# A change to a kernel

A Trainium2 kernel in raw Bass for eight cores. Each change is traced through the code before it is run; then its result is given, and at the end why.

## The kernel

This version passes the check below. Parts that the changes do not touch are left out, as marked.

~~~python
import numpy as np
import ml_dtypes
from contextlib import ExitStack
import concourse.bass as bass
import concourse.mybir as mybir
from concourse.bass_utils import run_bass_kernel_spmd
F32 = mybir.dt.float32
BF16 = mybir.dt.bfloat16
AF = mybir.ActivationFunctionType
ALU = mybir.AluOpType
AX = mybir.AxisListType
S = 2048
E = 2048
NH = 16
NKV = 4
NGH = 12
INTER = 5632
NIC = INTER // 128
NEC = E // 128
NTT = S // 128
NG = 4
EPS_LN = 1e-5
EPS_RMS = 1e-6
INV_SQRT_D = float(1.0 / np.sqrt(128.0))
BMARGIN2 = 0.012
KB = 1024
NSLOT = 6
PIECE = 2048
P_K, P_Q, P_R, P_F = 0, 4, 20, 26
F_HALF = 2 * INTER // 128
P_F1 = P_F + 90
N_PIECE = P_F1 + F_HALF
NKU = 8
NCF = 1 + 1 + 3 + 12 + 2 * NIC
NQK = NKU + 32
NUNIT = NQK + 12
NPAIR = NQK // 2
NSTEP = NIC
NROW = NIC // 2
PRODUCTS = ("A11", "S1", "S2", "S5", "A22", "S7", "S6")
DOWN = ("M5", "M3", "M7", "M1", "M6", "M2", "M4")
DOWN_A = {"M5": 0, "M7": 1, "M1": 2, "M6": 3, "M2": 4}
DOWN_B = {"M3": 0, "M7": 1, "M1": 2, "M6": 3, "M4": 4}
DOWN_S = {"M3": 0, "M7": 1, "M6": 2, "M4": 3}
NPC = 6
NHP = 11
NSB = 5
NROW_PIECES = NIC // 4
DCOLS = NIC * 512
NGO = 4
NXW = 8
AHEAD = 5
NOS = 8
NVS = 8
VLAG = 3
NQUAD = 16 * (1 + 2 + 3 + 4)
VSUM_G = 2
def _ap(h, off, dims):
    return bass.AP(h, off, dims)
def group_of(p):
    return (1, 0, 2, 3)[p]
def quads_before(p, h):
    return 16 * sum(group_of(pp) + 1 for pp in range(p)) + h * (group_of(p) + 1)
def vector_summed(g, i):
    return g >= VSUM_G and i < g
def vector_quads_before(p, h):
    return sum(16 * group_of(pp) for pp in range(p) if group_of(pp) >= VSUM_G) + (
        h * group_of(p) if group_of(p) >= VSUM_G else 0)
def vector_heads_before(p, h):
    return sum(16 for pp in range(p) if group_of(pp) >= VSUM_G) + (
        h if group_of(p) >= VSUM_G else 0)
def vector_read(k):
    for p in range(NG):
        n = 16 * (group_of(p) + 1)
        if k < n:
            h, i = divmod(k, group_of(p) + 1)
            return vector_quads_before(p, h) + i if vector_summed(group_of(p), i) else None
        k -= n
def fill_range(p, q):
    if p == 0:
        return 0, 0
    n = 16 * (group_of(p) + 1)
    return 64 * q // n, 64 * (q + 1) // n
def fill_tile(p, q):
    a, b = fill_range(p, q)
    return 16 * (p - 1) + b // 4 - 1 if b > a and b % 4 == 0 else None
def chunks(j):
    return 4 if j < NPC - 1 else 2
def last_pair(j):
    return min(2 * j + 1, NHP - 1)
def down_a(d, k, j):
    return NPC * (5 * d + DOWN_A[DOWN[k]]) + j
def down_b(d, k, hp):
    return NHP * (5 * d + DOWN_B[DOWN[k]]) + hp
def down_s(d, k, hp):
    return NHP * (4 * d + DOWN_S[DOWN[k]]) + hp
def b22_slot(d, j):
    return j + 3 * (d % 2)
def b22_loads(d):
    return 2 * (d // 2) + 1 + d % 2
def b11_slot(j):
    return (6, 7, 8, 0, 1, 2)[j]
def b11_loads(d, j):
    return 2 * (d // 2) + (1 if j < 3 else 2)
def output_tile(n):
    d, r = n // 16, n % 16
    s = d % 2
    if r < 4:
        return d // 2, r, s + 2
    if r < 8:
        return d // 2, r, s + 2
    t, own = (r - 8) // 2, (r - 8) % 2
    return d // 2, (t if own else 4 + t), s
def build_program():
    nc = bass.Bass("TRN2", target_bir_lowering=False)
    def dram(name, shape, dt, kind="ExternalInput"):
        return nc.dram_tensor(name, shape, dt, kind=kind)
    x_h = dram("x", [S, E], F32)
    wv_h = dram("wv", [4, 128, PIECE], F32)
    wk_h = dram("wk", [NKV, 128, PIECE], F32)
    wq_h = dram("wq", [NH, 128, PIECE], F32)
    wr_h = dram("wr", [6, 128, PIECE], F32)
    wg_h = dram("wg", [NIC, 128, PIECE], F32)
    wu_h = dram("wu", [NIC, 128, PIECE], F32)
    wd_h = dram("wd", [4, 128, DCOLS], F32)
    wo_h = dram("wo", [16, 128, PIECE], F32)
    cf_h = dram("cf", [128, NCF], F32)
    downs_h = dram("downs_r", [1, E], F32)
    cb_h = dram("cb", [128, 4 * 128], BF16)
    cosf_h = dram("cosf", [128, S], F32)
    sinf_h = dram("sinf", [128, S], F32)
    y_h = dram("y", [S, E], F32, "ExternalOutput")
    spk_h = dram("sp_k", [NKV, 128, S], BF16, "Internal")
    spv_h = dram("sp_v", [128, NTT * 512], BF16, "Internal")
    sprk_h = dram("sp_rk", [3, 128, S], BF16, "Internal")
    sprq_h = dram("sp_rq", [3, 128, S], BF16, "Internal")
    sprqu_h = dram("sp_rqu", [128, S], BF16, "Internal")
    sprks_h = dram("sp_rks", [128, S], BF16, "Internal")
    spq_h = dram("sp_q", [NG, NH, 128, 512], BF16, "Internal")
    spg_h = dram("sp_g", [S, E], BF16, "Internal")
    spo_h = dram("sp_o", [16, 128, PIECE], BF16, "Internal")
    wdb_h = dram("wd_b", [4, 128, DCOLS], BF16, "Internal")
    bst_h = dram("b_st", [4, 6], F32, "Internal")
    xnh_h = dram("sp_xn", [128, NEC * 1024], BF16, "Internal")
    mst_h = dram("m_st", [4, 20], F32, "Internal")
    with ExitStack() as L0:
        sbuf = lambda n, sh, dt: L0.enter_context(nc.sbuf_tensor(n, sh, dt))
        sem = lambda n: L0.enter_context(nc.semaphore(n))
        cb = sbuf("c_b", [128, 4 * 128], BF16)
        ident, onesm, blkm, tri = (cb[:, i * 128:(i + 1) * 128] for i in range(4))
        cf = sbuf("c_f", [128, NCF], F32)
        qnw, knw, gs_cols = cf[:, 0:1], cf[:, 1:2], cf[:, 2:5]
        gates_c, ups_c = cf[:, 17:17 + NIC], cf[:, 17 + NIC:17 + 2 * NIC]
        qnw_eff = sbuf("c_qnweff", [128, 1], F32)
        gs_half = sbuf("c_gshalf", [128, 1], F32)
        gsb = sbuf("c_gsb", [128, 12], F32)
        actcst = sbuf("c_actcst", [128, 8], F32)
        lnst = sbuf("st_ln", [128, 4 * 32], F32)
        maxq2 = sbuf("st_maxq2", [128, 64], F32)
        mst = sbuf("st_m", [128, 20], F32)
        mrb = sbuf("st_mrb", [128, 80], F32)
        kv2 = sbuf("st_kv2", [128, 8], F32)
        kvm = sbuf("st_kvm", [128, 4], F32)
        rst = sbuf("st_r", [128, 12], F32)
        rm = sbuf("st_rm", [128, 6], F32)
        rbc = sbuf("st_rbc", [128, 24], F32)
        rb12 = sbuf("st_rb12", [128, 12], F32)
        bneg = sbuf("st_bneg", [128, 64], F32)
        for i, v in enumerate((EPS_LN, EPS_RMS, 1e-30, BMARGIN2)):
            nc.const_aps.register(F32, v, actcst[:, i:i + 1])
        abase = (nc.sbuf_base + 31) // 32 * 32
        arena = sbuf("arena", [128, 204 * KB // 2], BF16)
        at = lambda n, kb, sh, dt: nc.alloc_sbuf_tensor_at(n, sh, dt, offset=abase + kb * KB)
        xn = at("xn", 0, [128, NEC * S], BF16)
        ring = at("ring", 64, [128, NSLOT * PIECE], BF16)
        hfm2 = at("hfm2", 132, [128, 20 * 1024], BF16)
        sg = at("sg", 88, [128, 2 * 1024], F32)
        downs_b = at("downs_b", 88, [128, 2 * 512], F32)
        xs1 = at("xs1", 104, [128, 3 * 4096], BF16)
        xs2 = at("xs2", 176, [128, 2 * 4096], BF16)
        snap = at("snap", 128, [128, 2 * 512], F32)
        snap1 = at("snap1", 172, [128, 512], F32)
        snap2 = at("snap2", 202, [128, 512], F32)
        w52 = [at("w52_0", 192, [128, 2048], BF16), at("w52_1", 96, [128, 2048], BF16)]
        w67 = [at("w67_0", 196, [128, 2048], BF16), at("w67_1", 100, [128, 2048], BF16)]
        w1 = [at("w1_0", 200, [128, 1024], BF16), at("w1_1", 174, [128, 1024], BF16)]
        aring = at("aring", 64, [128, 3 * 2048], BF16)
        bring = at("bring", 80, [128, 4 * 1024], BF16)
        gout = at("gout", 92, [128, NGO * 512], BF16)
        c11 = at("c11", 96, [128, 4 * 512], F32)
        c22 = [at("c22_0", 128, [128, 2 * 512], F32), at("c22_1", 172, [128, 2 * 512], F32)]
        c12 = at("c12", 184, [128, 2 * 512], F32)
        bres = [at(f"bres{i}", (76, 104, 108, 112, 116, 120, 124, 176, 180)[i], [128, PIECE], BF16)
                for i in range(9)]
        bstr = at("bstr", 192, [128, NSB * 1024], BF16)
        c21 = at("c21", 202, [128, 512], F32)
        xt = at("xt", 88, [128, 4 * E], F32)
# ... lines 198 to 226 left out
        with ExitStack() as PA:
            tp = PA.enter_context(nc.psum_tensor("tp", [128, 2 * E], BF16))
            vps = PA.enter_context(nc.psum_tensor("vps", [128, 2 * 512], F32))
        with ExitStack() as PB:
            ups = PB.enter_context(nc.psum_tensor("u_ps", [128, 2 * 1024], F32))
            sps = PB.enter_context(nc.psum_tensor("u_sum", [128, 1024], F32))
            rps = PB.enter_context(nc.psum_tensor("u_rot", [128, 1024], F32))
        with ExitStack() as PC:
            fps = PC.enter_context(nc.psum_tensor("f_ps", [128, 4096], F32))
        with ExitStack() as PD:
            dps = PD.enter_context(nc.psum_tensor("d_ps", [128, 4096], F32))
        with ExitStack() as PE_:
            sc = PE_.enter_context(nc.psum_tensor("sc", [128, 4 * 512], F32))
            ops = PE_.enter_context(nc.psum_tensor("o_ps", [128, 2 * 512], F32))
            sms = PE_.enter_context(nc.psum_tensor("sm_ps", [128, 512], F32))
            wps = PE_.enter_context(nc.psum_tensor("w_ps", [128, 512], F32))
        with ExitStack() as PF:
            fin = PF.enter_context(nc.psum_tensor("fin", [128, 4096], F32))
# ... lines 245 to 268 left out
        def ring_ap(i, a, n):
            o = (i % NSLOT) * PIECE + a
            return ring[:, o:o + n]
        def piece_loaded(eng, i):
            skipped = 1 if i >= P_F1 and i % NSLOT in (0, 1) else 0
            eng.wait_ge(ringL[i % NSLOT], 16 * (i // NSLOT + 1 - skipped))
        def piece_source(i):
            if i < P_Q:
                return wk_h, i - P_K
            if i < P_R:
                return wq_h, i - P_Q
            if i < P_F:
                return wr_h, i - P_R
            j = i - (P_F if i < P_F1 else P_F1)
            return (wg_h, wu_h)[j // 2 % 2], j // 4 + NROW * (j % 2)
        def piece_used(eng, i):
            if i < P_F:
                eng.wait_ge(uM, 2 * (i + 1))
            else:
                half = 0 if i < P_F1 else 1
                j = i - (P_F1 if half else P_F)
                eng.wait_ge(fP, 7 * (NSTEP * half + j // 2) + 5)
        def o_slot(i):
            return (i % NOS) * PIECE
        def o_loaded(eng, i):
            eng.wait_ge(oL[i % NOS], 16 * (i // NOS + 1))
        def o_used(eng, i):
            ge, hq = i // 4, i % 4
            if ge >= 12 and ge < 15:
                eng.wait_ge((oT if hq == 3 else oW), (4 if hq == 3 else 12) * ge + 4 * (hq % 3) + 4)
            elif hq == 3:
                eng.wait_ge(oT, 4 * (ge + 1))
            else:
                eng.wait_ge(oW, 3 * (4 * ge + 3) + hq + 1)
        def unit(u):
            if u < NKU:
                return "k", u // 2, u % 2
            if u < NQK:
                return "q", (u - NKU) // 2, u % 2
            return "r", (u - NQK) // 2, u % 2
        def value_slot(t):
            o = t % 4 * 512
            return vst[t % NVS // 4][:, o:o + 512]
        def hidden_home(ic):
            if ic < 8:
                return xn, ic * S + 1024, S
            if ic < NROW:
                return xn, 8 * S + (ic - 8) * 1024, 1024
            j = ic - NROW
            if j < 20:
                return hfm2, j * 1024, 1024
            return xn, 8 * S + (j - 20 + 14) * 1024, 1024
        def hidden(ic, a, n):
            t, o, _ = hidden_home(ic)
            return t[:, o + a:o + a + n]
        def hidden_block(t, i, j):
            h, o, stride = hidden_home(NROW * i + 4 * j)
            return _ap(h, o + 512 * t, [[h.shape[1], 128], [stride, chunks(j)], [1, 512]])
        def b11_home(j):
            h, o, stride = hidden_home(NROW + 4 * j)
            return h, o
        def down_tokens(d, k, hp, c, t):
            j, cc = hp // 2, hp % 2 * 2 + c
            if DOWN[k] == "M3":
                return hidden(2 * hp + c, t * 128, 128)
            if DOWN[k] == "M4":
                return hidden(NROW + 2 * hp + c, 512 + t * 128, 128)
            o = down_a(d, k, j) % 3 * 2048 + cc * 512 + t * 128
            return aring[:, o:o + 128]
        def b11_rows(d, hp, n):
            j, cc = hp // 2, hp % 2 * 2
            if d % 2:
                h, o = b11_home(j)
                return _ap(h, o + cc * 1024, [[h.shape[1], 128], [1024, n], [1, 512]])
            return _ap(bres[b11_slot(j)], cc * 512, [[PIECE, 128], [512, n], [1, 512]])
        def b22_rows(d, hp, n):
            return _ap(bres[b22_slot(d, hp // 2)], hp % 2 * 1024, [[PIECE, 128], [512, n], [1, 512]])
        def stream_rows(d, k, hp, n):
            return _ap(bstr, down_s(d, k, hp) % NSB * 1024,
                       [[NSB * 1024, 128], [512, n], [1, 512]])
# ... lines 349 to 360 left out
        def down_bank(d, k, t):
            b = 4 * ((d + k) % 2) + t
            return dps[:, b * 512:(b + 1) * 512]
        def down_pair_used(eng, d, k, hp):
            q = 7 * d + k
            if hp < NHP - 1:
                eng.wait_ge(fD, 10 * q + hp + 1)
            else:
                eng.wait_ge(dT, 4 * (q + 1))
        def b22_loaded(eng, d, j):
            eng.wait_ge(bresL[b22_slot(d, j)], 16 * b22_loads(d))
        def b11_loaded(eng, d, j):
            if d % 2:
                eng.wait_ge(b11L[j], 16 * (d // 2 + 1))
            else:
                eng.wait_ge(bresL[b11_slot(j)], 16 * b11_loads(d, j))
        def stream_loaded(eng, d, k, hp):
            n = down_s(d, k, hp)
            eng.wait_ge(sL[n % NSB], 16 * (n // NSB + 1))
        def c22_tile(t):
            return c22[t // 2][:, t % 2 * 512:(t % 2 + 1) * 512]
        def c11_tile(t):
            return c11[:, t * 512:(t + 1) * 512]
        def keys(kv, j):
            o = (2 * kv + j // 8) * 2048 + j % 8 * 128
            return kvt[:, o:o + 128]
        def values(kv, j):
            o = j // 2 * 2048 + 1024 + j % 2 * 512 + kv * 128
            return kvt[:, o:o + 128]
        def gate_slot(s):
            return gws[s // 4][:, s % 4 * 512:(s % 4 + 1) * 512]
        def step_pieces(n):
            half, m = n // NSTEP, n % NSTEP
            i = (P_F, P_F1)[half] + 2 * m
            return i, i + 1
        def step_set(n):
            return n % 2
        def xsum(i):
            return (xs1, xs1, xs1, xs2, xs2)[i][:, (0, 1, 2, 0, 1)[i] * 4096:
                                                ((0, 1, 2, 0, 1)[i] + 1) * 4096]
# ... lines 401 to 411 left out
        def product_tokens(k, ec):
            name = PRODUCTS[k]
            if name == "S2":
                return xn[:, ec * S:ec * S + 512]
            if name == "S5":
                return xn[:, ec * S + 512:ec * S + 1024]
            i = {"S1": 0, "A11": 1, "A22": 2, "S6": 3, "S7": 4}[name]
            return xsum(i)[:, ec * 512:(ec + 1) * 512]
        def kv_of(h):
            return h // 4
        def load_q(eng, p, half):
            eng.dma_start(
                out=qg[half][:, :],
                in_=_ap(spq_h, (group_of(p) * NH + 8 * half) * 128 * 512,
                        [[512, 128], [128 * 512, 8], [1, 512]]),
            ).then_inc(qL[half], 16)
# ... lines 428 to 443 left out
        with nc.Block("main") as block:
            @block.gpsimd
            def _(gpsimd):
                def load_wv(i):
                    gpsimd.dma_start(
                        out=wvs[:, i * PIECE:(i + 1) * PIECE],
                        in_=_ap(wv_h, i * 128 * PIECE, [[PIECE, 128], [1, PIECE]]),
                    ).then_inc(wvL[i], 16)
                def load_piece(i):
                    src, j = piece_source(i)
                    gpsimd.dma_start(
                        out=ring_ap(i, 0, PIECE),
                        in_=_ap(src, j * 128 * PIECE, [[PIECE, 128], [1, PIECE]]),
                    ).then_inc(ringL[i % NSLOT], 16)
# ... lines 458 to 463 left out
                def cast_down(n):
                    o = n // NROW_PIECES * 128 * DCOLS + n % NROW_PIECES * PIECE
                    gpsimd.dma_start(
                        out=_ap(wdb_h, o, [[DCOLS, 128], [1, PIECE]]),
                        in_=_ap(wd_h, o, [[DCOLS, 128], [1, PIECE]]),
                    ).then_inc(wC, 16)
                def cast_output(n):
                    o = n * 128 * PIECE
                    gpsimd.dma_start(
                        out=_ap(spo_h, o, [[PIECE, 128], [1, PIECE]]),
                        in_=_ap(wo_h, o, [[PIECE, 128], [1, PIECE]]),
                    ).then_inc(oC, 16)
                def down_source(d, i, h, j):
                    o = (d % 2 + 2 * h) * 128 * DCOLS + (NROW * i + 4 * j) * 512
                    return _ap(wdb_h, o, [[DCOLS, 128], [512, chunks(j)], [1, 512]])
# ... lines 479 to 575 left out
            def _(sync):
                def store_v(t):
                    sync.wait_ge(vE, t + 1)
                    sync.dma_start(
                        out=_ap(spv_h, t * 512, [[NTT * 512, 128], [1, 512]]),
                        in_=value_slot(t),
                    ).then_inc(vS[t % NVS], 16)
                def load_x(t):
                    sync.dma_start(
                        out=xt[:, (t % 4) * E:(t % 4 + 1) * E],
                        in_=_ap(x_h, t * 128 * E, [[E, 128], [1, E]]),
                    ).then_inc(xL[t % 4], 16)
# ... lines 588 to 649 left out
                def store_g(n):
                    hh, t, e = output_tile(n)
                    sync.wait_ge(gE, n + 1)
                    sync.dma_start(
                        out=_ap(spg_h, (hh * 8 + t) * 128 * E + e * 512, [[E, 128], [1, 512]]),
                        in_=gout[:, (n % NGO) * 512:(n % NGO + 1) * 512],
                    ).then_inc(gS[n % NGO], 16)
                def load_downs(d):
                    if d % 2 == 0:
                        sync.wait_ge(fH, NIC * (d // 2 + 1))
                    else:
                        sync.wait_ge(dO, 16 * d)
                    sync.dma_start(
                        out=downs_b[:, :],
                        in_=_ap(downs_h, d % 2 * 512, [[0, 128], [1024, 2], [1, 512]])
                    ).then_inc(iD, 16)
                def load_x_quadrant(out, t, e):
                    sync.dma_start(
                        out=out,
                        in_=_ap(xnh_h, 8 * e * 1024 + 512 * t,
                                [[NEC * 1024, 128], [1024, 8], [1, 512]]),
                    ).then_inc(xnL, 16)
# ... lines 672 to 681 left out
                def load_keys():
                    for kv in range(NKV):
                        sync.dma_start(
                            out=_ap(kvt, 2 * kv * 2048, [[8 * 2048, 128], [2048, 2], [1, 1024]]),
                            in_=_ap(spk_h, kv * 128 * S, [[S, 128], [1024, 2], [1, 1024]]),
                        ).then_inc(kL, 16)
# ... lines 688 to 737 left out
                for p in range(NG):
                    n = group_of(p) + 1
                    for q in range(16 * n):
# ... lines 741 to 748 left out
                        i = fill_tile(p, q)
                        if i is not None:
                            store_y(i)
                for i in range(48, 64):
# ... lines 753 to 756 left out
            def _(tensor):
# ... lines 758 to 810 left out
                def norm_relation(v):
                    po = (v % 2) * 1024
                    tensor.wait_ge(uSq, v + 1)
                    tensor.wait_ge(uX, NPAIR + v - NQK)
                    for q in range(2):
                        mm = tensor.matmul(
                            rps[:, q * 512:(q + 1) * 512], blkm,
                            usq[:, po + q * 512:po + (q + 1) * 512], start=True, stop=True)
                    mm.then_inc(uNS, 1)
# ... lines 820 to 921 left out
                    for d in (2 * half, 2 * half + 1):
                        for k in range(7):
                            down_product(d, k)
                def scores(p, h, i, k):
                    kv = kv_of(h)
                    g = group_of(p)
                    cols = [128 * c if i == g else 0 for c in range(4)]
                    outs = []
                    for c in range(4):
                        o0 = c * 512 + (cols[c] if c % 2 == 0 else 0)
                        outs.append(sc[:, o0:o0 + 512 - cols[c]])
                    def banks_free(a):
                        if k == 0:
                            tensor.wait_ge(dV, 60 + 12 + 2 * a + 2)
                        else:
                            tensor.wait_ge(eEx, 2 * (k - 1) + a + 1)
                    def pair_relation(c):
                        a = c % 2
                        kc = h * 1024 + (2 * i + c // 2) * 128
                        tensor.matmul(
                            outs[c], rks[64 * a:64 * a + 64, kc:kc + 128],
                            rqs[p % 2][64 * a:64 * a + 64, h * 512 + cols[c]:(h + 1) * 512],
                            start=True, stop=False)
                    def strip_relation(c):
                        kc = (h - 4) * 512 + i * 128
                        mm = tensor.matmul(
                            outs[c], rkn[32 * c:32 * c + 32, kc:kc + 128],
                            rqn[p % 2][32 * c:32 * c + 32, (h - 4) * 512 + cols[c]:(h - 3) * 512],
                            start=(c >= 2), stop=(c < 2))
                        if c == 1:
                            mm.then_inc(eC, 1)
                    def product(c):
                        j = 4 * i + c
                        strip = 4 <= h < NGH
                        mm = tensor.matmul(
                            outs[c],
                            keys(kv, j),
                            qg[h // 8][:, h % 8 * 512 + cols[c]:(h % 8 + 1) * 512],
                            start=(h >= NGH or (strip and c < 2)), stop=not (strip and c < 2))
                        if c == 3 or (c == 1 and not strip):
                            mm.then_inc(eC, 1)
                    banks_free(0)
                    if h < 4:
                        pair_relation(0)
                        pair_relation(1)
                    product(0)
                    product(1)
                    banks_free(1)
                    if h < 4:
                        pair_relation(2)
                        pair_relation(3)
                    elif h < NGH:
                        for c in range(4):
                            strip_relation(c)
                    product(2)
                    product(3)
                def weighted_values(p, h, i, k):
                    g = group_of(p)
                    x = 16 * p + h
                    kv = kv_of(h)
                    slot = (k % 3) * 2048
                    for c in range(4):
                        if i == 0 and c == 0:
                            if x < 2:
                                tensor.wait_ge(dV, 60 + 16 + x + 1)
                            else:
                                tensor.wait_ge(eNo, x - 1)
                        if c % 2 == 0:
                            if i == g:
                                tensor.wait_ge(eTr, 2 * x + c // 2 + 1)
                            else:
                                tensor.wait_ge(eEx, 2 * k + c // 2 + 1)
                        n0 = 128 * c if i == g else 0
                        off = slot + ((0, 512, 1024, 1280)[c] if i == g else 512 * c)
                        j = 4 * i + c
                        mm = tensor.matmul(
                            ops[:, (x % 2) * 512 + n0:(x % 2 + 1) * 512],
                            values(kv, j),
                            pt[:, off:off + 512 - n0],
                            start=(j == 0), stop=(j == 4 * g + 3))
                    if vector_summed(g, i):
                        mm.then_inc(eQ, 1)
                        return
                    first = i == g if g >= VSUM_G else i == 0
                    if first:
                        if x == 0:
                            tensor.wait_ge(dV, 79)
                        else:
                            tensor.wait_ge(eSc, x)
                    for c in range(4):
                        n0 = 128 * c if i == g else 0
                        off = slot + ((0, 512, 1024, 1280)[c] if i == g else 512 * c)
                        mm = tensor.matmul(
                            sms[:, n0:512], onesm, pt[:, off:off + 512 - n0],
                            start=(first and c == 0),
                            stop=(i == g and c == 3 and g < VSUM_G))
                    mm.then_inc(eQ, 1)
                def vector_sums(p, h):
                    x = 16 * p + h
                    tensor.wait_ge(eHl, vector_heads_before(p, h) + 1)
                    for w in range(2):
                        mm = tensor.matmul(
                            sms[:, :], onesm,
                            hilo[:, (x % 2) * 1024 + w * 512:(x % 2) * 1024 + (w + 1) * 512],
                            start=False, stop=(w == 1))
                    mm.then_inc(eSm, 1)
                def project(p, e, t, hq, out):
                    i = 16 * p + e * 4 + hq
                    if t == 0:
                        o_loaded(tensor, i)
                    if e == 0 and t == 0:
                        tensor.wait_ge(eNo, 16 * p + 4 * hq + 4)
                    for hi in range(4):
                        h = 4 * hq + hi
                        lo = (p % 2) * NH * 512 + h * 512 + t * 128
                        mm = tensor.matmul(
                            out, ob[:, lo:lo + 128],
                            oring[:, o_slot(i) + hi * 512:o_slot(i) + (hi + 1) * 512],
                            start=(h == 0), stop=(h == NH - 1))
                    mm.then_inc(oT if hq == 3 else oW, 1)
                tensor.wait_ge(kL, 16 * 53)
                pending = None
                unsummed = None
                k = 0
                for p in range(NG):
                    n_i = group_of(p) + 1
                    tensor.wait_ge(rL[p % 2], 16 * 12 * (p // 2 + 1))
                    for h in range(NH):
                        if h % 8 == 0:
                            tensor.wait_ge(qL[h // 8], 16 * (p + 1))
                        for i in range(n_i):
                            scores(p, h, i, k)
                            if unsummed is not None:
                                vector_sums(*unsummed)
                                unsummed = None
                            if pending is not None:
                                weighted_values(*pending)
                                if (pending[2] == group_of(pending[0])
                                        and group_of(pending[0]) >= VSUM_G):
                                    unsummed = pending[:2]
                            pending = (p, h, i, k)
                            k += 1
                            for w in range(*fill_range(p, h * n_i + i)):
                                n = 16 * (p - 1) + w // 4
                                if w % 4 == 0:
                                    if n == 0:
                                        tensor.wait_ge(dV, 80)
                                    else:
                                        tensor.wait_ge(oV, n)
                                project(p - 1, w // 16, w // 4 % 4, w % 4, wps[:, :])
                weighted_values(*pending)
                vector_sums(NG - 1, NH - 1)
                for e in range(4):
                    order = [(hq, t) for hq in range(4) for t in range(4)]
                    if e == 3:
                        order = [(hq, t) for t in range(4) for hq in range(4)]
                    for hq, t in order:
                        if hq == 0:
                            if e == 0 and t % 2 == 0:
                                tensor.wait_ge(eEx, 2 * (NQUAD - 1) + t // 2 + 1)
                            elif e == 1 and t < 2:
                                tensor.wait_ge(eNo, 63 + t)
                            elif e == 1:
                                tensor.wait_ge((eSc, oV)[t - 2], (64, 48)[t - 2])
                            elif e >= 2:
                                tensor.wait_ge(oV, 48 + 4 * (e - 2) + t + 1)
                        bank = 4 * (e % 2) + t
                        project(3, e, t, hq, fin[:, bank * 512:(bank + 1) * 512])
            @block.scalar
            def _(scalar):
                scalar.wait_ge(cst, 1)
                def evac_v(t):
                    scalar.wait_ge(vM, t + 1)
                    if t >= NVS:
                        scalar.wait_ge(vS[t % NVS], 16 * (t // NVS))
                    scalar.copy(value_slot(t), vps[:, (t % 2) * 512:(t % 2 + 1) * 512]).then_inc(vE, 1)
                def evac_t(t):
                    scalar.wait_ge(aT, t + 1)
                    scalar.copy(
                        _ap(xn, t * 128, [[NEC * S, 128], [S, NEC], [1, 128]]),
                        _ap(tp, (t % 2) * E, [[2 * E, 128], [128, NEC], [1, 128]]),
                    ).then_inc(aE, 1)
                def inverse_std(t):
                    o = (t % 4) * 32
                    scalar.wait_ge(aS, t + 1)
                    scalar.activation(lnst[:, o + 26:o + 27], lnst[:, o + 25:o + 26], AF.Ln,
                                      bias=EPS_LN)
                    scalar.drain()
                    scalar.activation(lnst[:, o + 27:o + 28], lnst[:, o + 26:o + 27], AF.Exp,
                                      scale=-0.5).then_inc(aR, 1)
                scalar.activation(lnst[:, 126:127], actcst[:, 2:3], AF.Ln)
                inverse_std(0)
                inverse_std(1)
                for t in range(NTT):
                    evac_t(t)
                    if t + 2 < NTT:
                        inverse_std(t + 2)
                    if t >= VLAG:
                        evac_v(t - VLAG)
                for t in range(NTT - VLAG, NTT):
                    evac_v(t)
                for u in range(NUNIT):
                    kind, oc, hh = unit(u)
                    po = (u % 2) * 1024
                    scalar.wait_ge(uM, u + 1)
                    if u >= 2:
                        if u - 2 < NQK:
                            scalar.wait_ge(uSm, u - 1)
                        else:
                            scalar.wait_ge(uNS, NPAIR + u - 1 - NQK)
                    scalar.activation(usq[:, po:po + 1024], ups[:, po:po + 1024],
                                      AF.Square).then_inc(uSq, 1)
                    if kind == "r":
                        continue
                    scalar.wait_ge(uSm, u + 1)
                    scalar.activation(uln[:, :], sps[:, :], AF.Ln, bias=EPS_RMS,
                                      scale=1.0 / 128.0).then_inc(uLn, 1)
                    scalar.drain()
                    if u >= 2:
                        scalar.wait_ge(uH, u - 1)
                    scalar.activation(urs[:, po:po + 1024], uln[:, :], AF.Exp,
                                      scale=-0.5).then_inc(uRs, 1)
                    scalar.wait_ge(uH, u + 1)
                    if u >= 2:
                        scalar.wait_ge(uNS, u // 2)
                    scalar.activation(usq2[:, po:po + 1024], uhat[:, po:po + 1024],
                                      AF.Square).then_inc(uN, 1)
                def bounds():
                    scalar.wait_ge(bD, 1)
                    scalar.activation(maxq2[:, :], maxq2[:, :], AF.Ln, bias=1e-30)
                    scalar.activation(kvm[:, :], kvm[:, :], AF.Ln, bias=1e-30)
                    scalar.wait_ge(bL, 32)
                    scalar.activation(rbc[:, :], rbc[:, :], AF.Ln, bias=1e-30).then_inc(bN, 1)
                    scalar.wait_ge(bP, 1)
                    scalar.activation(maxq2[:, :], maxq2[:, :], AF.Exp, scale=0.5, bias=BMARGIN2)
                    scalar.activation(rb12[:, :], rb12[:, :], AF.Exp, scale=0.5,
                                      bias=BMARGIN2).then_inc(bN, 1)
                def load_values():
                    scalar.wait_ge(dA, down_a(3, 5, NPC - 1) + 1)
                    scalar.dma_start(
                        out=_ap(kvt, 1024, [[8 * 2048, 128], [2048, 8], [1, 1024]]),
                        in_=_ap(spv_h, 0, [[NTT * 512, 128], [1024, 8], [1, 1024]]),
                    ).then_inc(kL, 16)
                    for h in range(4, NGH):
                        for r in range(4):
                            scalar.dma_start(
                                out=rkn[32 * r:32 * r + 32, (h - 4) * 512:(h - 3) * 512],
                                in_=_ap(sprk_h, 32 * h * S + r * 128,
                                        [[S, 32], [512, 4], [1, 128]]),
                            ).then_inc(kL, 16)
                def gate(n, value):
                    scalar.wait_ge(dO, n + 1)
                    if n >= NGO:
                        scalar.wait_ge(gS[n % NGO], 16 * (n // NGO))
                    scalar.activation(gout[:, (n % NGO) * 512:(n % NGO + 1) * 512],
                                      value, AF.Silu).then_inc(gE, 1)
                def last_gates(d):
                    for t in range(4):
                        gate(16 * d + 8 + 2 * t, c22_tile(t))
                        gate(16 * d + 9 + 2 * t, c11_tile(t))
                def down_copies(d, k):
                    if d % 2 and k == 0:
                        scalar.wait_ge(gE, 16 * d)
                    for t in range(4):
                        scalar.wait_ge(dT, 4 * (7 * d + k) + t + 1)
                        scalar.copy((c11_tile, c22_tile)[k](t), down_bank(d, k, t)).then_inc(dC, 1)
                for half in range(2):
                    for m in range(NSTEP):
                        n = NSTEP * half + m
                        row, up = n // 2, n % 2
                        if half == 1 and m == 0:
                            for i in range(NGO):
                                scalar.wait_ge(gS[i], 16 * (32 // NGO))
                        scalar.wait_ge(fP, 7 * n + 1)
                        if n >= 1:
                            scalar.wait_ge(fC, 3 * n - 2)
                        scalar.copy(snap[:, 0:512], fps[:, 2048 * up + 1024:2048 * up + 1536]
                                    ).then_inc(fA, 1)
                        scalar.wait_ge(fP, 7 * n + 2)
                        if n >= 1:
                            scalar.wait_ge(fC, 3 * n - 1)
# ... lines 1203 to 1230 left out
                def log_sum(x):
                    so = (x % 2) * 512
                    p, h = x // 16, x % 16
                    if group_of(p) >= VSUM_G:
                        scalar.wait_ge(eSm, vector_heads_before(p, h) + 1)
                    else:
                        scalar.wait_ge(eQ, quads_before(p, h + 1))
                    if x >= 2:
                        scalar.wait_ge(eNo, x - 1)
                    scalar.activation(rcp[:, so:so + 512], sms[:, :], AF.Ln).then_inc(eSc, 1)
                def inverse_sum(x):
                    so = (x % 2) * 512
                    scalar.drain()
                    scalar.activation(rcp[:, so:so + 512], rcp[:, so:so + 512], AF.Exp,
                                      scale=-1.0).then_inc(eRc, 1)
                scalar.wait_ge(bB, 1)
                k = 0
                last = None
                for p in range(NG):
                    g = group_of(p)
                    for h in range(NH):
                        col = 4 * h + g
                        for i in range(g + 1):
                            for a in range(2):
                                scalar.wait_ge(eC, 2 * k + a + 1)
                                if k >= 3:
                                    scalar.wait_ge(eQ, k - 2)
                                    n = vector_read(k - 3)
                                    if n is not None and a == 0:
                                        scalar.wait_ge(eAc, n + 1)
                                lo, n = 0, 1024
# ... lines 1262 to 1268 left out
                            k += 1
                            if last is not None and i == (1 if g >= VSUM_G else 0):
                                log_sum(last)
                            if last is not None and i == min(1, g):
                                inverse_sum(last)
                        last = 16 * p + h
                log_sum(last)
                inverse_sum(last)
            @block.vector
            def _(vector):
# ... lines 1279 to 1281 left out
                def constants():
                    vector.wait_ge(iL, 16)
                    vector.tensor_scalar(qnw_eff[:, :], qnw, INV_SQRT_D, None, ALU.mult)
                    vector.tensor_scalar(gs_half[:, :], gs_cols[:, 0:1], 0.5, None, ALU.mult)
                    vector.scalar_tensor_tensor(gsb[:, :], cf[:, 5:17], -1.0, cf[:, 5:17],
                                                ALU.mult, ALU.max)
                def stats(t):
                    o = (t % 4) * 32
                    vector.wait_ge(xL[t % 4], 16 * (t // 4 + 1))
                    for c in range(4):
                        vector.bn_stats(
                            lnst[:, o + 6 * c:o + 6 * c + 6],
                            xt[:, (t % 4) * E + c * 512:(t % 4) * E + (c + 1) * 512])
                    vector.drain()
                    vector.bn_aggr(lnst[:, o + 24:o + 26], lnst[:, o:o + 24]).then_inc(aS, 1)
# ... lines 1297 to 1314 left out
                def pair_max(w):
                    vector.wait_ge(uNS, w + 1)
                    col = 16 + w if w < NKV else w - NKV
                    vector.reduce_max(mst[:, col:col + 1], rps[:, 0:512], AX.X).then_inc(uX, 1)
                def relation_max(v):
                    r = v - NQK
                    vector.wait_ge(uNS, NPAIR + r + 1)
                    vector.reduce_max(rst[:, r:r + 1], rps[:, :], AX.X).then_inc(uX, 1)
                def x_part(t, e):
                    return _ap(xn, 8 * e * S + 512 * t, [[NEC * S, 128], [S, 8], [1, 512]])
                def x_sum_out(i):
                    t, o = (xs1, xs1, xs1, xs2, xs2)[i], (0, 1, 2, 0, 1)[i] * 4096
                    return _ap(t, o, [[t.shape[1], 128], [512, 8], [1, 512]])
# ... lines 1328 to 1381 left out
                    def hidden_rows(a):
                        ic = row % NROW + NROW * a
                        vector.wait_ge(fSi, 2 * row + a + 1)
                        vector.drain()
                        vector.scalar_tensor_tensor(
                            hidden(ic, 0, 1024), fps[:, 2048 + 1024 * a:3072 + 1024 * a],
                            ups_c[:, ic:ic + 1], sg[:, a * 1024:(a + 1) * 1024],
                            ALU.mult, ALU.mult).then_inc(fH, 1)
# ... lines 1390 to 1413 left out
                for u in range(NUNIT):
# ... lines 1415 to 1421 left out
                    if kind == "r":
# ... lines 1423 to 1427 left out
                        if oc % 3 == 0:
                            if oc < 3:
                                vector.tensor_copy(rout[:, ro + 1024:ro + 2048], pv)
                            else:
                                vector.tensor_scalar(rout[:, ro + 1024:ro + 2048], pv,
                                                     gs_half[:, 0:1], None, ALU.mult)
                        if oc < 3:
                            gc = gs_half[:, 0:1] if oc == 0 else gs_cols[:, oc:oc + 1]
                            vector.tensor_scalar(rout[:, ro:ro + 1024], pv, gc, None,
                                                 ALU.mult).then_inc(uH, 1)
                        else:
# ... lines 1439 to 1498 left out
                def bounds():
                    vector.wait_ge(bN, 2)
                    vector.tensor_tensor(rb12[:, :], rb12[:, :], gsb[:, :], ALU.mult)
                    vector.tensor_scalar(bneg[:, 48:64], maxq2[:, 48:64], -1.0, None, ALU.mult)
                    vector.drain()
                    vector.scalar_tensor_tensor(
# ... lines 1505 to 1560 left out
                        vector.wait_ge(dC, 8 * d + 4 + t + 1)
                        if t >= 2:
                            vector.wait_ge(gE, 16 * d + t - 1)
                        if t == 0:
                            vector.wait_ge(iD, 16 * (d + 1))
                        vector.tensor_tensor(out, s3, s5, ALU.add)
                        vector.drain()
                        vector.tensor_tensor(out, out, hi, ALU.mult).then_inc(dO, 1)
                        return
                    if k == 0:
                        return
                    vector.wait_ge(dT, 4 * (7 * d + k) + t + 1)
                    vector.drain()
                    if DOWN[k] == "M7":
                        vector.tensor_tensor(s5, bank, s5, ALU.subtract).then_inc(dV, 1)
                    elif DOWN[k] == "M1":
                        vector.tensor_tensor(s5, bank, s5, ALU.add)
                        vector.tensor_tensor(s3, bank, s3, ALU.add).then_inc(dV, 1)
                    elif DOWN[k] == "M6":
                        vector.tensor_tensor(s3, bank, s3, ALU.add).then_inc(dV, 1)
                        vector.tensor_tensor(s5, s5, lo, ALU.mult)
                    elif DOWN[k] == "M2":
                        vector.tensor_tensor(s3, s3, bank, ALU.subtract)
                        vector.drain()
                        vector.tensor_tensor(s3, s3, hi, ALU.mult).then_inc(dO, 1)
                    else:
                        vector.tensor_tensor(c21[:, :], bank, lo, ALU.mult).then_inc(dV, 1)
                        vector.drain()
                        vector.tensor_tensor(s3, c21[:, :], s3, ALU.add).then_inc(dO, 1)
                        vector.tensor_tensor(s5, c21[:, :], s5, ALU.add).then_inc(dO, 1)
                def keep_m2(d, t):
                    vector.wait_ge(gE, 16 * d + 4 + t + 1)
                    vector.tensor_tensor(c22_tile(t), down_bank(d, 5, t), downs_b[:, 0:512],
                                         ALU.mult).then_inc(dV, 1)
                def down_step(d):
                    for k in range(7):
                        for j in range(NPC):
                            if DOWN[k] in DOWN_A and (k > 0 or d % 2 or j >= 2):
                                a_sum(d, k, j)
                            if DOWN[k] in DOWN_B:
                                for hp in range(2 * j, last_pair(j) + 1):
                                    b_sum(d, k, hp)
                            if k == 6 and j >= 3:
                                keep_m2(d, j - 3)
                            if j >= 2 and k > 0:
                                down_combine(d, k - 1, j - 2)
                            elif j >= 2 and d % 2:
                                down_combine(d - 1, 6, j - 2)
                            if d == 0 and k == 1 and j % 2:
                                (bound_maxima, bound_products, bounds)[j // 2]()
                            if k == 6 and j == NPC - 1:
                                keep_m2(d, 3)
                            if d == 1 and k in (5, 6) and j in (1, 3, 5):
                                i = (j + 1) // 2 + (3 if k == 6 else 0) - 1
                                if i < 5:
                                    second_x_sum(i)
                for half in range(2):
                    for m in range(NSTEP):
                        if m + 1 < NSTEP:
                            weight_sums(NSTEP * half + m + 1)
                        else:
                            a_sum(2 * half, 0, 0)
                            a_sum(2 * half, 0, 1)
                        combine(NSTEP * half + m)
                    down_step(2 * half)
                    down_step(2 * half + 1)
                    if half == 0:
                        weight_sums(NSTEP)
                    for t in range(4):
                        down_combine(2 * half + 1, 6, t)
                def add_quad(k, i):
                    po = (k % 3) * 2048
                    if i == 0:
                        vector.wait_ge(eEx, 2 * k + 2)
                        vector.drain()
                        vector.tensor_tensor(acc[:, :], pt[:, po:po + 1024],
                                             pt[:, po + 1024:po + 2048],
                                             ALU.add).then_inc(eAc, 1)
                        return
                    for a in range(2):
                        vector.wait_ge(eEx, 2 * k + a + 1)
                        vector.drain()
                        v = vector.tensor_tensor(
                            acc[:, :], acc[:, :],
                            pt[:, po + a * 1024:po + (a + 1) * 1024], ALU.add)
                    v.then_inc(eAc, 1)
                def split_sum(p, h):
                    x = 16 * p + h
                    n = vector_heads_before(p, h)
                    ho = (x % 2) * 1024
                    vector.drain()
                    vector.tensor_tensor(acc[:, 0:512], acc[:, 0:512], acc[:, 512:1024], ALU.add)
                    if n >= 2:
                        vector.wait_ge(eSm, n - 1)
                    vector.drain()
                    vector.tensor_copy(hilo[:, ho:ho + 512], acc[:, 0:512])
                    vector.drain()
                    vector.tensor_tensor(hilo[:, ho + 512:ho + 1024], acc[:, 0:512],
                                         hilo[:, ho:ho + 512], ALU.subtract).then_inc(eHl, 1)
                def normalise(x):
                    p, h = x // 16, x % 16
                    so = (x % 2) * 512
                    oo = (p % 2) * NH * 512 + h * 512
                    vector.wait_ge(eRc, x + 1)
                    if x == 0:
                        vector.wait_ge(gE, 64)
                    if p >= 2 and h == 0:
                        vector.wait_ge(oT, 16 * (p - 1))
                    vector.tensor_tensor(ob[:, oo:oo + 512], ops[:, so:so + 512],
                                         rcp[:, so:so + 512], ALU.mult).then_inc(eNo, 1)
                def output(i, acc):
                    s = i % NXW
                    vector.wait_ge(oT, i + 1)
                    vector.wait_ge(wL[s], 32 * (i // NXW + 1))
                    vector.tensor_tensor(
                        wtmp[:, (i % 2) * 512:(i % 2 + 1) * 512], acc,
                        gate_slot(s), ALU.mult).then_inc(oV, 1)
                    vector.drain()
                    vector.tensor_tensor(
                        xw[:, s * 512:(s + 1) * 512],
                        wtmp[:, (i % 2) * 512:(i % 2 + 1) * 512],
                        xw[:, s * 512:(s + 1) * 512], ALU.add).then_inc(oY, 1)
                k = 0
                last = None
                for p in range(NG):
                    g = group_of(p)
                    for h in range(NH):
                        for i in range(g + 1):
                            if vector_summed(g, i):
                                add_quad(k, i)
                            if i == g:
                                po = (k % 3) * 2048
                                for a in range(2):
                                    vector.wait_ge(eEx, 2 * k + a + 1)
                                    blocks = _ap(pt, po + 1024 * a,
                                                 [[3 * 2048, 128], [(512, 256)[a], 2], [1, 128]])
                                    vector.tensor_tensor(
                                        blocks, blocks,
                                        _ap(cb, 3 * 128, [[4 * 128, 128], [0, 2], [1, 128]]),
                                        ALU.mult).then_inc(eTr, 1)
                            if last is not None and i == min(g, VSUM_G):
                                normalise(last)
                            n = fill_tile(p, h * (g + 1) + i)
                            if n is not None:
                                output(n, wps[:, :])
                            if i == g and g >= VSUM_G:
                                split_sum(p, h)
                            k += 1
                        last = 16 * p + h
                normalise(last)
                for n in range(48, 64):
                    bank = 4 * (n // 4 % 2) + n % 4
                    output(n, fin[:, bank * 512:(bank + 1) * 512])
    return nc
def r_stores(r):
    n = 0
    for q in range(r % 2, r + 1, 2):
        n += 2 if (q // 2) % 3 == 0 else 1
    return n
def _prep_host(inputs):
    f32 = np.float32
    arr = lambda n: np.asarray(inputs[n], f32)
    g = {}
    strips = lambda WT: np.ascontiguousarray(
        WT.reshape(16, 128, WT.shape[1] // 128, 128).transpose(2, 1, 0, 3)
    ).reshape(WT.shape[1] // 128, 128, PIECE)
    g["wv"] = np.ascontiguousarray(
        arr("L0_attn_Wv").T.reshape(4, 4, 128, 512).transpose(0, 2, 1, 3)).reshape(4, 128, PIECE)
    g["wk"] = strips(arr("L0_attn_Wk").T)
    g["wq"] = strips(arr("L0_attn_Wq").T)
    g["wr"] = np.concatenate([strips(arr("L0_attn_Wrq").T), strips(arr("L0_attn_Wrk").T)])
    g["wg"] = strips(arr("L0_ffn_gate_w").T)
    g["wu"] = strips(arr("L0_ffn_up_w").T)
    blocks = lambda WT: np.ascontiguousarray(
        WT.reshape(-1, 4, 128, 4, 512).transpose(3, 0, 2, 1, 4)).reshape(-1, 128, PIECE)
    g["wd"] = np.ascontiguousarray(
        arr("L0_ffn_down_w").T.reshape(NIC, 128, 4, 512).transpose(2, 1, 0, 3)
    ).reshape(4, 128, DCOLS)
    g["wo"] = blocks(arr("L0_attn_Wo").T)
    gs = arr("L0_attn_graph_scale")
    g["cf"] = np.ascontiguousarray(np.concatenate([
        arr("L0_attn_q_norm_w").reshape(128, 1), arr("L0_attn_k_norm_w").reshape(128, 1),
        np.repeat(gs, 32).reshape(3, 128).T, np.tile(gs.reshape(1, 12), (128, 1)),
        arr("L0_ffn_gate_s").reshape(NIC, 128).T, arr("L0_ffn_up_s").reshape(NIC, 128).T], axis=1))
    g["downs_r"] = np.ascontiguousarray(arr("L0_ffn_down_s").reshape(1, E))
    bf = ml_dtypes.bfloat16
    g["cb"] = np.concatenate([
        np.eye(128), np.ones((128, 128)), np.kron(np.eye(4), np.ones((32, 32))),
        np.triu(np.ones((128, 128)))], axis=1).astype(bf)
    t = np.arange(S, dtype=np.float64)
    invf = 1.0 / (10000.0 ** (np.arange(0, 128, 2, dtype=np.float64) / 128.0))
    fr = np.outer(t, invf)
    emb = np.concatenate([fr, fr], axis=-1)
    g["cosf"] = np.ascontiguousarray(np.cos(emb).T.astype(f32))
    g["sinf"] = np.ascontiguousarray((np.sin(emb) * np.repeat([1.0, -1.0], 64)).T.astype(f32))
    return g
def kernel(**inputs):
    shared = _prep_host(inputs)
    x = np.asarray(inputs["L0_attn_x"], np.float32)
    nc = build_program()
    in_maps = []
    for c in range(8):
        m = dict(shared)
        m["x"] = np.ascontiguousarray(x[c])
        in_maps.append(m)
    res = run_bass_kernel_spmd(nc, in_maps, core_ids=list(range(8)))
    return np.stack([res.results[c]["y"] for c in range(8)], axis=0)
~~~

## The check

Each version is built for the chip and then run in the instruction-level simulator with its race detector on. The run must end, and the outputs must be finite and agree with the reference within bounds. A version can fail by a data race, a semaphore race, a deadlock, NaN or inf, wrong values, a read of memory that it has not written, or a refusal by the build. The simulator fills memory that was never written with NaN and refuses most reads of bytes that still belong to an earlier tile.

## Change 1, to the kernel above

~~~diff
--- before.py
+++ after.py
@@ -54,7 +54,7 @@
 NVS = 8
 VLAG = 3
 NQUAD = 16 * (1 + 2 + 3 + 4)
-VSUM_G = 2
+VSUM_G = 1
 def _ap(h, off, dims):
     return bass.AP(h, off, dims)
 def group_of(p):
@@ -1059,6 +1059,9 @@
                                 if (pending[2] == group_of(pending[0])
                                         and group_of(pending[0]) >= VSUM_G):
                                     unsummed = pending[:2]
+                                if unsummed is not None and (p, h) == (1, 0):
+                                    vector_sums(*unsummed)
+                                    unsummed = None
                             pending = (p, h, i, k)
                             k += 1
                             for w in range(*fill_range(p, h * n_i + i)):
@@ -1698,7 +1701,7 @@
                                         blocks, blocks,
                                         _ap(cb, 3 * 128, [[4 * 128, 128], [0, 2], [1, 128]]),
                                         ALU.mult).then_inc(eTr, 1)
-                            if last is not None and i == min(g, VSUM_G):
+                            if last is not None and i == min(g, 2):
                                 normalise(last)
                             n = fill_tile(p, h * (g + 1) + i)
                             if n is not None:
~~~

### Trace

1. Hunks in order.
 - `VSUM_G = 1`: alters `vector_summed`, `vector_quads_before`, `vector_heads_before`, `vector_read`, the `first`/`stop` flags on `sms`, and the place and wait of `log_sum`. Touches `acc`, `hilo`, `pt`, `sms`, eAc, eHl, eSm, eSc.
 - Tensor loop: an immediate `vector_sums(*unsummed)` at `(p, h) == (1, 0)`. Touches `sms`, `hilo`, eHl, eSm.
 - Vector loop: `normalise(last)` at `min(g, 2)` instead of `min(g, VSUM_G)`.

2. Counts. `group_of` gives g = 1, 0, 2, 3. Panel p=0 becomes vector-summed for i=0; p=1 stays on TensorE.
 - `vector_heads_before`: p=0 gives h, p=1 gives 16, p=2 gives 16+h, p=3 gives 32+h.
 - `vector_quads_before`: p=0 gives h, p=2 gives 16+2h, p=3 gives 48+3h. Each `add_quad` increments eAc once, so 16 after p=0 and 48 after p=2 agree.
 - eHl and eSm advance once per summed head: 16, 32, 48. The base for p=2 matches.

3. Can `pt` be overwritten before `add_quad` has read it? In p=0, exp of k=3 waits `eAc, n + 1` with `vector_read(0)` = 0, so eAc ≥ 1. For k=4, `vector_read(1)` is None, since i=1 is the diagonal, and eQ ≥ 2 covers TensorE. For k=31, `vector_read(28)` = 14, so eAc ≥ 15. At k=51, k-3=48 is the first quad of p=2 and gives 16, so eAc ≥ 17. Every vector-read slot is guarded.

4. `sms` in p=0. At (0,h,0) `weighted_values(0,h-1,1)` has `first = i == g` true: c=0 starts with n0=0 over all 512 columns, and c=1..3 accumulate without stop. At (0,h,1) `vector_sums(0,h-1)` adds hi and lo with `stop=(w == 1)` and increments eSm. The next start waits `eSc, x`, so the bank was read before. The Trainium skill's PSUM page has the first matmul clear the bits and the later ones add; the start covers the full width, so no stale column joins. The i=0 quad reaches the sum only through `acc`, once.

5. Steady state in p=0: is there a cycle? Scalar at (0,h,1) runs exp, then `log_sum(h-1)`, waiting eSm ≥ h. TensorE supplies it at (0,h,1) after scores of k=2h+1, which need only the exp of 2h. That `vector_sums` needs eHl ≥ h from vector at (0,h-1,1), placed after `normalise(h-2)`. This needs eRc ≥ h-1, hence eSm ≥ h-1, one head earlier. For h=1 `normalise` is skipped in (0,0,1) because `last` is None. The chain always steps back one head, so it ends.

6. Boundary to p=1. At (1,0,0), k=32, TensorE issues scores, then `weighted_values(0,15,1)` (eSc ≥ 15, from scalar at (0,15,1)), then the new immediate sum, waiting eHl ≥ 16 from vector at (0,15,1). The fill 0..4 follows, and `project` with hq=3 waits eNo ≥ 16. `normalise(15)` runs on vector at (1,0,0) and needs `log_sum(15)`, which waits eSm ≥ 16, already issued. `output(0)` comes after `normalise`, so it does not block it. `unsummed = None` prevents a second issue at (1,1,0). There `weighted_values(1,0,0)` waits eSc ≥ 16, met by `log_sum(15)`.

7. Boundaries to p=2 and p=3. `weighted_values(1,15,0)` has group 0, so nothing becomes unsummed. `log_sum(31)` waits eQ ≥ 48 at (2,0,1). Fill w=3 falls at q=2, and `normalise(31)` runs at i=2 before `output(16)`. At (3,0,0) the fill is only w=0 and needs eNo ≥ 36, already passed. After the loop, `vector_sums(NG - 1, NH - 1)` waits eHl ≥ 48, the final count.

8. `hilo` and `acc` reuse. For p=0, n and x are both h; for p=2, x=32+h and n=16+h have the same parity, so `eSm, n - 1` protects the right half. `add_quad` drains before overwriting `acc`, and `split_sum` drains between dependent operations.

9. `normalise`: `min(g, 2)` equals the old expression with the old constant, so positions are i=1, 0, 2, 2. Left at `VSUM_G` it would have moved in p=2 and p=3.

10. First writes of `acc` and `hilo` now fall in p=0. Could an earlier occupant still be live? `acc` is written after `eEx, 2 * k + 2`, behind the first scores on TensorE (after `kL, 16 * 53`) and the scalar program before exp. The allocations of both are in left-out lines, so overlap with `gout`, whose stores are DMAs, cannot be settled. Nothing printed shows one.

11. Numerics: an fp32-style sum split into two parts already serves p=2 and p=3; p=0 has only one full quad to add.

12. Forecast: no printed line leads to a failure. The riskiest new access is the early `acc` write; `vector.wait_ge(eEx, 2 * k + 2)` orders it behind the engines' earlier work, while DMA occupants remain unseen. The riskiest wait, `eNo` ≥ 16 in the first fill, is met by the added `vector_sums(*unsummed)`. A pass is expected, with a data race over the unseen placement as the main alternative.

Verdict before the run: it passes the check (chance of passing: 70 in 100).

### Result

The version passed the check. It also gave the right result on a Trainium2 chip.

## Why change 1 passed

A near version deadlocked:

~~~text
DeadlockException: Deadlock detected!
simulate(): machine quiescent with 5 timeline(s) still parked — deadlock:
  Core 0: PE waits for DVE, DVE waits for ACT, ACT waits for PE.
  Core 0: PE is stuck at I-13889 (EventSemaphore, just before kernel.py:1037): eNo (Sem210) is 15 and must be >= 16. DVE I-25226 (TensorTensor, kernel.py:1669) would add 1, but comes 1 instruction after I-25225, where DVE is stuck; 48 more instructions would add to it.
[cut]
~~~

From that version to this one:

~~~diff
--- before.py
+++ after.py
@@ -1060,4 +1060,7 @@
                                         and group_of(pending[0]) >= VSUM_G):
                                     unsummed = pending[:2]
+                                if unsummed is not None and (p, h) == (1, 0):
+                                    vector_sums(*unsummed)
+                                    unsummed = None
                             pending = (p, h, i, k)
                             k += 1
~~~

With `VSUM_G = 1`, panel p=0 (g=1) ends its `sms` sum in `vector_sums`, and `log_sum` waits for eSm instead of eQ. The place most easily broken is the boundary to p=1.

At (1,0,0) TensorE issues `weighted_values(0,15,1)`, which only sets `unsummed`. The loop's older call to `vector_sums` stands before that point, so its next chance is (1,1,0). But `fill_range(1, 0)` is 0 to 4, so four `project` calls follow at once, and hq=3 waits `eNo` ≥ 16.

The near version lacks the added call. Its message has PE at eNo 15, needing 16. By the code, DVE's `normalise(15)` needs eRc ≥ 16, ACT's `log_sum(15)` needs eSm ≥ 16, and PE would issue that sum only after the fill. This fits the reported PE, DVE, ACT cycle. DVE stuck at I-25225 is likely that eRc wait; the printed part does not name it.

The added lines under `(p, h) == (1, 0)` issue the sum before the fill. Its `eHl` ≥ 16 comes from `split_sum` at (0,15,1). `unsummed = None` stops a second issue.

The rule comes from the code: in one engine's program order, an instruction that feeds a wait through other engines must come before that wait.

The trace in hindsight. The forecast was right. Step 6 decided it: it put the immediate sum ahead of the fill and followed eHl ≥ 16, `log_sum(15)`, `normalise(15)` and eNo ≥ 16, the chain in which the near version stopped. Step 12 named that same wait and the line that meets it.



Step 10 rested on left-out allocations of `acc` and `hilo`; the pass settles that doubt for the simulator, and the right result on the chip agrees. Step 11 assumed a precision, since neither dtype is printed; the check settles the values. Step 7 stopped at w=0 for p=3. The fourth fill, at (3,0,3), waits eNo ≥ 48, which `normalise(47)` at i=2 gives, so that gap closes.

To carry over. When a kernel moves part of a sum to another engine and defers its closing matmul by one loop trip, check at each panel boundary that this matmul is issued before any wait on the same engine that depends on its result. Trace the boundary where the next panel has only one trip per head.
